# A change to a kernel

A Trainium2 kernel in raw Bass. Each change is traced through the code before it is run; then its result is given, and at the end why.

## The inputs

From the reference program:

~~~python
kernel_name = 'mk_gnn_ffn_d4_gnn_r32_e4e3f5'
~~~

The reference program's inputs, by name, type and shape:

~~~text
x: float32 [625, 768]
src: int32 [20000]
dst: int32 [20000]
edge_type_3: int32 [20000]
L0_gnn_W1s: float32 [768, 768]
L0_gnn_b1s: float32 [768]
L0_gnn_W1d: float32 [768, 768]
L0_gnn_b1d: float32 [768]
L0_gnn_attn1: float32 [8, 96]
L0_gnn_ln1_w: float32 [768]
L0_gnn_ln1_b: float32 [768]
L0_gnn_Wos: float32 [768, 768]
L0_gnn_bos: float32 [768]
L0_gnn_Wod: float32 [768, 768]
L0_gnn_bod: float32 [768]
L0_gnn_attno: float32 [1, 768]
L0_gnn_lno_w: float32 [768]
L0_gnn_lno_b: float32 [768]
L0_ffn_ln_w: float32 [768]
L0_ffn_w_router: float32 [768, 16]
L0_ffn_wi: float32 [16, 768, 96]
L0_ffn_wo: float32 [16, 96, 768]
L1_gnn_W1: float32 [1024, 768]
L1_gnn_att_src1: float32 [8, 128]
L1_gnn_att_dst1: float32 [8, 128]
L1_gnn_b1: float32 [1024]
L1_gnn_W2: float32 [768, 1024]
L1_gnn_att_src2: float32 [1, 768]
L1_gnn_att_dst2: float32 [1, 768]
L1_gnn_b2: float32 [768]
L1_ffn_w1: float32 [96, 768]
L1_ffn_b1: float32 [96]
L1_ffn_alpha_w1: float32 [96]
L1_ffn_alpha_a1: float32 [768]
L1_ffn_w2: float32 [768, 96]
L1_ffn_b2: float32 [768]
L1_ffn_alpha_w2: float32 [768]
L1_ffn_alpha_a2: float32 [96]
L2_gnn_W1: float32 [3, 768, 768]
L2_gnn_q1: float32 [768, 4]
L2_gnn_k1: float32 [768, 4]
L2_gnn_b1: float32 [768]
L2_gnn_W2: float32 [3, 768, 768]
L2_gnn_q2: float32 [768, 1]
L2_gnn_k2: float32 [768, 1]
L2_gnn_b2: float32 [768]
L2_ffn_gate_w: float32 [32, 768]
L2_ffn_W1: float32 [32, 768, 64]
L2_ffn_b1: float32 [32, 64]
L2_ffn_W2: float32 [32, 64, 64]
L2_ffn_b2: float32 [32, 64]
L2_ffn_W3: float32 [32, 64, 256]
L2_ffn_b3: float32 [32, 256]
L2_ffn_Wl: float32 [32, 256, 768]
L2_ffn_bl: float32 [32, 768]
L3_gnn_W1: float32 [768, 768]
L3_gnn_b1: float32 [768]
L3_gnn_W2: float32 [768, 768]
L3_gnn_b2: float32 [768]
L3_ffn_router_w: float32 [768, 8]
L3_ffn_w_gate: float32 [8, 768, 768]
L3_ffn_w_up: float32 [8, 768, 768]
L3_ffn_w_down: float32 [8, 768, 768]
L3_ffn_ws_gate: float32 [768, 96]
L3_ffn_ws_up: float32 [768, 96]
L3_ffn_ws_down: float32 [96, 768]
L3_ffn_sg_w: float32 [768, 1]
L3_ffn_sg_b: float32 [1]
~~~

## The kernel

This version passes the check below. Parts that the changes do not touch are left out, as marked.

~~~python
from contextlib import ExitStack, contextmanager
import concourse.bass as bass
from concourse import mybir
ALU = mybir.AluOpType
ACT = mybir.ActivationFunctionType
F32 = mybir.dt.float32
F16 = mybir.dt.float16
BF16 = mybir.dt.bfloat16
I32 = mybir.dt.int32
U32 = mybir.dt.uint32
AX_X = mybir.AxisListType.X
P = 128
NODES = 625
T = (NODES + P - 1) // P
NP = T * P
# ... lines 16 to 19 left out
ET = 160
# ... lines 21 to 25 left out
    def __init__(self, sem, credit=CREDIT):
        self.sem, self.base = sem, credit
    def at(self, n):
        return self.base + n
    def close(self, n):
        self.base += n
class Steps:
    def __init__(self, engine, counter):
        self.engine, self.counter, self.first, self.k = engine, counter, counter.base, 0
    def then(self, instruction):
        instruction.then_inc(self.counter.sem, 1)
        self.k += 1
        self.engine.wait_ge(self.counter.sem, self.first + self.k)
    def mark(self, instruction):
        instruction.then_inc(self.counter.sem, 1)
        self.k += 1
        return self.first + self.k
# ... lines 43 to 47 left out
    def loop(self, start, end, per):
        self.done()
        base = self.counter.base
        with self.engine.Fori(start, end) as i:
            self.first, self.k = base + (i - start) * per, 0
            yield i
            assert self.k == per, (self.k, per)
        self.first, self.k = base + (end - start) * per, 0
# ... lines 56 to 73 left out
def scratch(nc, m, ctx):
    m.stage += 1
    stage = m.stage
    return lambda name, shape, dt: ctx.enter_context(nc.sbuf_tensor(f"{name}_{stage}", shape, dt))
def setup(nc, m, g, one):
    x, src, dst, etype = (g[k] for k in ("x", "src", "dst", "edge_type_3"))
# ... lines 80 to 85 left out
    m.after = one("after", [P, P], F32)
# ... lines 87 to 89 left out
    m.HT = one("HT", [P, KD, NP], F32)
    m.eps5 = one("eps5", [P, 1], F32)
    m.eps6 = one("eps6", [P, 1], F32)
    m.from_row = one("from_row", [P, ET], U32)
    m.to_row = one("to_row", [P, ET], U32)
# ... lines 95 to 98 left out
    m.rank = one("rank", [P, 32], F32)
    m.zero = one("zero", [P, 1], F32)
    m.part = one("part", [P, 1], F32)
    m.stats = one("row_stats", [P, T, 2, 6], F32)
    with ExitStack() as ctx:
        sb = scratch(nc, m, ctx)
        iota = sb("iota", [P, NP], I32)
        part = sb("part", [P, 1], I32)
        iota_f = sb("iota_f", [P, NP], F32)
        part_f = sb("part_f", [P, 1], F32)
        ends = sb("ends", [P, 3, ET], I32)
# ... lines 110 to 196 left out
    def close(self):
        n = len(self.relations)
        self.loads[0].close(16 * ((n + 1) // 2)), self.loads[1].close(16 * (n // 2))
        self.logs.close(n), self.logged.close(n), self.ready.close(n), self.stored.close(16 * n)
def normalise(nc, m, src, dst, eps, scale=None, shift=None, turned=None, ahead=None, onto=None, known=False):
    with ExitStack() as ctx:
        sb = scratch(nc, m, ctx)
# ... lines 204 to 208 left out
        var_ready, dev_ready, ready, params = (m.c[k] for k in ("variance_ready", "deviation_ready", "rows_ready", "params"))
        with nc.Block(no_gpsimd_drain=True) as block:
            @block.sync
            def _(sp):
                if scale is not None:
                    sp.dma_start(affine[:, 0], scale.partition_broadcast(P)).then_inc(params.sem, 16)
                    sp.dma_start(affine[:, 1], shift.partition_broadcast(P)).then_inc(params.sem, 16)
# ... lines 216 to 266 left out
        ins = nc.vector.bn_stats(m.stats[:, t, h], rows[:, t, h * 384:(h + 1) * 384])
    return ins
def turn_rows(nc, m, pe, rows):
    ready, turned, saved = m.c["rows_ready"], m.c["transposed"], m.c["columns_ready"]
    nk = rows.shape[2] // P
    for t in range(T):
        pe.wait_ge(ready.sem, ready.at(t + 1))
        pe.wait_ge(saved.sem, saved.at(t - 1))
# ... lines 275 to 278 left out
def save_turned(nc, m, act, columns):
    turned, saved = m.c["transposed"], m.c["columns_ready"]
    nk = columns.shape[1]
    for t in range(T):
        act.wait_ge(turned.sem, turned.at(t + 1))
        for k0 in range(0, nk, 4):
            n = min(4, nk - k0)
            src = m.psum[:, 2 * (t % 2) + k0 // 4, 0:n * P].rearrange("p (k c) -> p k c", k=n)
            ins = nc.scalar.activation(columns[:, k0:k0 + n, t * P:(t + 1) * P], src, ACT.Copy)
        ins.then_inc(saved.sem, 1)
# ... lines 289 to 291 left out
    def __init__(self, key, turned, vectors, r=P, own=False, factor=1.0):
        self.key, self.turned, self.r, self.own, self.factor = key, turned, r, own, factor
        self.vectors = [v if len(v.shape) == 2 else v.rearrange("(f o) -> f o", o=1) for v in vectors]
# ... lines 295 to 297 left out
def score_vectors(g, stage):
    flat = lambda a: a.rearrange("h c -> (h c)")
    scored = lambda k: ScoreVectors(f"L2_{k}", [g[f"L2_gnn_W{k}_turned"][r] for r in range(3)], [g[f"L2_gnn_k{k}"], g[f"L2_gnn_q{k}"]])
    if stage == "edges_1":
        return [ScoreVectors("L0_2", [g["L0_gnn_Wos_turned"], g["L0_gnn_Wod_turned"]], [flat(g["L0_gnn_attno"])], factor=0.2), scored(2)]
    made = [ScoreVectors(f"L1_{k}", [g[f"L1_gnn_W{k}"]], [flat(g[f"L1_gnn_att_src{k}"]), flat(g[f"L1_gnn_att_dst{k}"])], own=(k == 1))
            for k in (1, 2)]
    return made + [scored(1)]
class Merger:
    BANK = 7
# ... lines 308 to 311 left out
        self.coef = {v.key: sb(f"vectors_{v.key}", [v.r, v.chunks, v.n], F32) for v in groups}
# ... lines 313 to 318 left out
    def load_vectors(self, sp):
        for v in self.groups:
            at = 0
            for vector in v.vectors:
                with self.nc.allow_non_contiguous_dma("a few thousand numbers"):
                    sp.dma_start(self.coef[v.key][:, :, at:at + vector.shape[1]], vector.rearrange("(j r) n -> r j n", r=v.r)).then_inc(self.coef_in.sem, 16)
# ... lines 325 to 332 left out
    def pieces(self, first, last):
        made = [piece for n in range(first, last) for piece in [(n, k) for k in range(self.items[n][0].kk)] + [None] * 3]
# ... lines 335 to 338 left out
    def product(self, pe, n, k):
        v, _ = self.items[n]
        at = sum(u.kk * u.columns for u, _ in self.items[:n]) + k * v.columns
        if n == 0 and k == 0:
            pe.wait_ge(self.coef_in.sem, self.coef_in.at(16 * self.loads))
        if k == 0:
            pe.wait_ge(self.turned_in.sem, self.turned_in.at(16 * sum(u.chunks for u, _ in self.items[:n + 1])))
# ... lines 346 to 351 left out
    def empty_bank(self, dve):
        dve.wait_ge(self.ready.sem, self.ready.at(len(self.items)))
        at = 0
        for v, k in self.items:
            src = self.m.psum[:, self.BANK, at:at + v.kk * v.columns].rearrange("p (k n) -> p k n", k=v.kk)
            self.nc.vector.tensor_scalar(self.m.merged[v.key][:, k], src, v.factor, None, ALU.mult)
            at += v.kk * v.columns
    def close(self):
        self.coef_in.close(16 * self.loads), self.turned_in.close(16 * self.chunks_loaded), self.ready.close(len(self.items))
class Job:
    def __init__(self, weights, rows, bias=None, scale=None, merged=None, vector=None, heads=0, scores=None, order="p n -> p n", sizes={}, bias_by=None,
                 to_dram=None):
        self.weights, self.rows, self.bias, self.scale, self.merged = weights, rows, bias, scale, merged
        self.scores, self.order, self.sizes, self.vector, self.heads = scores, order, sizes, vector, heads
        self.bias_by, self.to_dram = bias_by, to_dram
class Projection:
    def __init__(self, nc, m, sb, jobs, loads=()):
# ... lines 369 to 381 left out
    def load(self, sp, j):
        job, c = self.jobs[j], self.counters[j % 2]
        sp.dma_start(self.weights[:, j % 2, :, 0:self.width], job.weights.rearrange("(k p) f -> p k f", p=P)).then_inc(c.sem, 16)
        if job.bias is not None:
            sp.dma_start(self.bias[:, j % 2], job.bias.partition_broadcast(P)).then_inc(c.sem, 16)
    def start(self, sp):
        for to, source in self.loads:
            sp.dma_start(to, source).then_inc(self.m.c["coef_loaded"].sem, 16)
# ... lines 390 to 392 left out
    def clear_tables(self, sp):
        m = self.m
        sp.wait_ge(m.c["floor_ready"].sem, m.c["floor_ready"].at(1))
        for table, filled in ((m.grid, m.zeros), (m.grid1[0], m.floor), (m.grid1[1], m.floor), (m.tokens, m.zeros)):
            table = table.rearrange("(p r) h -> p (r h)", p=P)
            n = max(n for n in range(1, filled.shape[1] + 1) if table.shape[1] % n == 0)
            for k in range(0, table.shape[1], 8 * n):
                to = table[:, k:min(k + 8 * n, table.shape[1])].rearrange("p (r n) -> p r n", n=n)
                sp.dma_start(to, filled[:, 0:n].unsqueeze(1).to_broadcast(list(to.shape))).then_inc(m.c["zeros_out"].sem, 16)
                m.clearing += 1
    def run(self, columns, logs=None, clear=False):
# ... lines 404 to 417 left out
        used, ready, saved, placed, coef_in, stored = (m.c[k] for k in names)
# ... lines 419 to 421 left out
        with nc.Block(no_gpsimd_drain=True) as block:
            @block.sync
            def _(sp):
# ... lines 425 to 429 left out
                for j in range(2, J):
                    sp.wait_ge(used.sem, used.at(j - 1))
                    sp.wait_ge(saved.sem, saved.at((j - 1) * T))
                    self.load(sp, j)
                for j, job in enumerate(jobs):
                    if job.to_dram is not None:
                        for t in range(T):
                            sp.wait_ge(saved.sem, saved.at(j * T + t + 1))
                            sp.dma_start(job.to_dram[t * P:(t + 1) * P], job.rows[:, t]).then_inc(stored.sem, 16)
# ... lines 439 to 448 left out
            def _(pe):
                for j in range(J):
                    pe.wait_ge(load[j % 2].sem, load[j % 2].at(per * (j // 2 + 1)))
                    if extra:
                        pe.wait_ge(placed.sem, placed.at(j + 1))
                    for t in range(T):
                        u = j * T + t
                        pe.wait_ge(saved.sem, saved.at(u - 1))
# ... lines 457 to 464 left out
            def _(dve):
                steps = Steps(dve, m.c["dve_step"])
                def place_merged(j):
                    if j >= 2:
                        dve.wait_ge(used.sem, used.at(j - 1))
                    nc.vector.tensor_copy(weights[:, j % 2, :, width:width + extra], jobs[j].merged).then_inc(placed.sem, 1)
                def merge_rows(j, k):
# ... lines 472 to 477 left out
                    if k == kk - 1:
                        dve.sem_inc(placed.sem, 1)
# ... lines 480 to 485 left out
                for j, job in enumerate(jobs):
# ... lines 487 to 494 left out
                    for t in range(T):
# ... lines 496 to 503 left out
                        src = m.psum[:, bank:bank + parts, 0:w]
# ... lines 505 to 511 left out
                        if extra:
                            src = m.psum[:, bank + score_bank, score_at:score_at + extra].rearrange(job.order, **job.sizes)
                            if job.bias_by is not None:
                                ins = nc.vector.tensor_tensor(job.scores(t), src, self.bias_score[:].rearrange(job.order, **job.sizes), ALU.add)
                            else:
                                ins = nc.vector.tensor_copy(job.scores(t), src)
                        ins.then_inc(saved.sem, 1)
# ... lines 519 to 522 left out
            n = (J + 1 - k) // 2
            load[k].close(per * n)
        used.close(J), ready.close(J * T), saved.close(J * T), stored.close(16 * stores)
        coef_in.close(16 * len(self.loads))
        if logs is not None:
# ... lines 528 to 534 stand in the diff
    to_dram = m.to_dram[heads]
    with ExitStack() as ctx:
        sb = scratch(nc, m, ctx)
        low = sb("low", [P, D], F32)
        summed = sb("summed", [P, 2, W], F32)
        work = sb("work", [P, 2, D], F32)
        params = m.c["params"]
        source_rows = sb("source_rows", [P, U, W], F32)
        target_rows = sb("target_rows", [P, U, W], F32)
        score = sb("score", [P, U, heads], F32)
        part = sb("part", [P, 2, heads], F32)
        C = len(passes)
        HOTS = 4
        distance = sb("distance", [P, 2, NP], F16)
        to_hot = sb("to_hot", [P, HOTS, NP], BF16)
        from_hot = sb("from_hot", [P, HOTS, NP], BF16)
# ... lines 551 to 554 left out
        merger = Merger(nc, m, sb, vectors)
        landed = [m.c[f"pair_{j}"] for j in range(U)]
        scored, scattered = m.c["score_ready"], [m.c[k] for k in ("scattered_a", "scattered_b")[:len(grids)]]
        G = len(grids)
        to_ready, from_ready, hots_used, counted, emptied = (
            m.c[k] for k in ("targets_ready", "sources_ready", "onehots_used", "counts_final", "counts_saved"))
        TURNS = ET // U
        H = 2
        strip = work[:, 0, 0:NP]
        logs, logged, log_made, logs_out = (m.c[k] for k in ("logs_ready", "logs_done", "log_made", "logs_out"))
# ... lines 565 to 574 stand in the diff
        EARLY, LATER = 3, (10, 20)
        assert C == 2 or EARLY + len(LATER) == len(merger.items)
        def wide(t):
            return m.psum[:, t, :]
        def narrow(t):
            return m.psum[:, T + t // 4, (t % 4) * P:(t % 4 + 1) * P]
        with nc.Block(no_gpsimd_drain=True) as block:
            @block.gpsimd
# ... lines 583 to 589 stand in the diff
                def scatter(n):
                    pool.wait_ge(scored.sem, scored.at(n + 1))
                    k = n % G
                    if n >= G:
                        pool.wait_ge(scattered[k].sem, scattered[k].at(16 * (n // G)))
                    nc.gpsimd.indirect_dma_start(
                        out=grids[k], out_offset=bass.IndirectOffsetOnAxis(ap=m.cell[:, n:n + 1], axis=0),
                        in_=score[:, n % U], in_offset=None).then_inc(scattered[k].sem, 16)
                if heads > 1:
                    pool.wait_ge(m.c["zeros_out"].sem, m.c["zeros_out"].at(16 * m.clearing))
                for n in range(ET + LAG):
                    if n < ET:
                        gather(n)
                    if n >= LAG:
                        scatter(n - LAG)
                for slot in scattered:
                    pool.wait_ge(slot.sem, slot.at(16 * ET // G))
# ... lines 607 to 620 stand in the diff
                                dve.wait_ge(hots_used.sem, hots_used.at(q - HOTS + 1))
# ... lines 622 to 627 stand in the diff
                                weighed = steps.mark(nc.vector.scalar_tensor_tensor(w, z[:, 0:D], 0.0, low[:], ALU.max, ALU.mult, accum_out=part[:, j % 2]))
                            if j:
                                finish(j - 1, reduced)
                            reduced = weighed
                            if heads > 1:
                                steps.await_(weighed)
                                reduced = steps.mark(nc.vector.tensor_reduce(part[:, j % 2], w.rearrange("p (h c) -> p h c", h=heads),
                                                                             AX_X, ALU.add))
                        finish(U - 1, reduced)
                def finish(j, reduced):
# ... lines 638 to 643 stand in the diff
                    nc.vector.tensor_copy(strip[:, 512:NP], m.psum[:, T + 1, 0:P]).then_inc(strip_saved.sem, 1)
                    nc.vector.tensor_copy(to[:, :, 0:512], m.psum[:, 0:T, :])
                    dve.wait_ge(strip_turned.sem, strip_turned.at(n_pass + 1))
                    nc.vector.tensor_copy(to[:, 0:4, 512:NP], m.psum[:, T, :].rearrange("p (t c) -> p t c", t=4))
                    nc.vector.tensor_copy(to[:, 4, 512:NP], narrow(4)).then_inc(emptied.sem, 1)
                half = TURNS // 2
                turns(0, half, 0)
                save_counts(0, counts)
                dve.wait_ge(emptied.sem, emptied.at(1))
                if C == 2:
                    steps.then(nc.vector.tensor_scalar(log[:], counts[:], 1.0, None, ALU.max))
                    steps.then(nc.vector.tensor_scalar(mask, counts[:], 0.0, MASK, ALU.is_equal, ALU.mult))
                    dve.sem_inc(logs.sem, 1)
                    turns(half, half + 1, 1)
# ... lines 658 to 660 left out
                    turns(half + 1, TURNS, 1)
                    dve.wait_ge(logs_out.sem, logs_out.at(16))
                    save_counts(1, log)
                    merger.empty_bank(dve)
                else:
# ... lines 666 to 674 stand in the diff
                def turns(start, end, n_pass):
                    with act.Fori(start, end) as i:
                        for j in range(U * H):
                            q = H * U * i + j
                            tile = q - n_pass * ET
                            act.wait_ge(far.sem, far.at(2 * q - 2))
                            nc.scalar.activation(distance[:, j % 2], m.iota16[:], ACT.Abs, bias=m.minus_to[:, bass.ds(tile, 1)]).then_inc(far.sem, 1)
                            act.wait_ge(hots_used.sem, hots_used.at(q - HOTS + 1))
                            act.wait_ge(far.sem, far.at(2 * q + 1))
                            nc.scalar.activation(to_hot[:, j % HOTS], distance[:, j % 2], ACT.Relu, bias=m.ones[:, 0:1], scale=-1.0).then_inc(to_ready.sem, 1)
                            act.sem_inc(far.sem, 1)
# ... lines 686 to 690 left out
                else:
                    for e in range(experts):
                        act.wait_ge(combined.sem, combined.at(e + 1))
# ... lines 694 to 696 left out
                        nc.scalar.activation(made[0:HID + 1, e % 2].rearrange("p (c n) -> p c n", c=2), m.psum[0:HID + 1, b:b + 2, 0:384],
                                             ACT.Copy).then_inc(saved.sem, 1)
            @block.tensor
            def _(pe):
# ... lines 701 to 708 left out
                for n_pass in range(C):
                    if n_pass:
                        pe.wait_ge(emptied.sem, emptied.at(n_pass))
# ... lines 712 to 721 left out
                    for part, (start, end) in enumerate(zip(cuts, cuts[1:])):
# ... lines 723 to 725 left out
                        for piece in pieces[part * len(pieces) // parts:(part + 1) * len(pieces) // parts]:
                            if piece is not None:
                                merger.product(pe, *piece)
                    for j in range(HOTS):
                        product(q + ET - HOTS + j, j, last=(j == HOTS - 1))
                    pe.wait_ge(hots_used.sem, hots_used.at(q + ET))
                    pe.sem_inc(counted.sem, 1)
                    pe.wait_ge(strip_saved.sem, strip_saved.at(n_pass + 1))
                    for t in range(T):
                        ins = nc.tensor.transpose(narrow(t), strip[:, t * P:(t + 1) * P], m.ident[:])
# ... lines 736 to 742 stand in the diff
                        if e >= 2:
                            pe.wait_ge(saved.sem, saved.at(e - 1))
                        for c in range(2):
                            for k in range(2):
                                ins = nc.tensor.matmul(m.psum[0:HID + 1, 2 * (e % 2) + c, 0:384], third[:, e % 2, k],
                                                       last[:, e % 2, k, c * 384:(c + 1) * 384], start=(k == 0), stop=(k == 1))
                        ins.then_inc(combined.sem, 1)
            @block.sync
# ... lines 751 to 762 stand in the diff
                    sp.dma_start(m.logs[3].rearrange("(t p) s -> p t s", p=P), log[:]).then_inc(logs_out.sem, 16)
                    sp.wait_ge(counts_out.sem, counts_out.at(16))
                    sp.wait_ge(logs_out.sem, logs_out.at(16))
                else:
                    sp.wait_ge(emptied.sem, emptied.at(2))
                    sp.dma_start(rows(saves[1]), rest).then_inc(counts_out.sem, 16)
                    sp.wait_ge(counts_out.sem, counts_out.at(32))
                    for e in range(experts + 1):
                        if e + 3 in LATER:
                            merger.load_item(sp, EARLY + LATER.index(e + 3))
                        if e < experts:
                            if e >= 2:
                                sp.wait_ge(combined.sem, combined.at(e - 1))
                            p, half = divmod(e, 2)
                            sp.dma_start(third[:, e % 2].rearrange("p k f -> p (k f)"),
                                         g["L2_ffn_W3"][p, :, half * 2 * (HID + 1):(half + 1) * 2 * (HID + 1)]).then_inc(given[e % 2].sem, 16)
                            sp.dma_start(last[:, e % 2].rearrange("p k f -> p (k f)"),
                                         g["L2_ffn_Wl"][p, :, half * 2 * D:(half + 1) * 2 * D]).then_inc(given[e % 2].sem, 16)
                        if e:
                            sp.wait_ge(saved.sem, saved.at(e))
# ... lines 783 to 790 stand in the diff
        to_ready.close(C * ET), from_ready.close(C * ET), hots_used.close(C * ET), counted.close(C), strip_saved.close(C), strip_turned.close(C), emptied.close(2)
        counts_out.close(16 if C == 2 else 32), merger.close()
# ... lines 793 to 799 stand in the diff
                c.close(16 * experts // 2)
        if heads > 1:
            m.c["zeros_out"].close(16 * m.clearing)
def attend(nc, m, relations, heads, width, values, out, grids=None, broad=None, near=None, logs=(), late=None, bias=None, onto=None, columns=None, ahead=None):
    R, Hn = relations, heads
# ... lines 805 to 811 left out
    with ExitStack() as ctx:
        sb = scratch(nc, m, ctx)
        log = sb("log_t", [P, 2, R, NP], F32)
        G = 0 if grids is None else len(grids)
# ... lines 816 to 823 left out
        row = sb("row", [P, Hn * width], F32) if bias is not None else None
        params, out_turned, out_saved = m.c["params"], m.c["transposed"], m.c["columns_ready"]
        nk = Hn * width // P
        AFTER = 5
        with nc.Block(no_gpsimd_drain=True) as block:
            @block.sync
            def _(sp):
                for t in range(T):
# ... lines 832 to 839 left out
                    for k in range(G):
                        sp.dma_start(cells[k][:, t % 2], grids[k].rearrange("(d s) h -> d s h", s=NP)[rows]).then_inc(c.sem, 16)
                    if bias is not None and t == 0:
                        sp.dma_start(row[:], bias.partition_broadcast(P)).then_inc(params.sem, 16)
                    if late is not None and t == 2:
                        sp.dma_start(m.counts[late].rearrange("(t p) s -> p t s", p=P), m.HT[:, 0:T]).then_inc(m.c["counts_out"].sem, 16)
# ... lines 846 to 861 left out
            def _(dve):
                steps = Steps(dve, m.c["dve_step"])
                def scores(t, h):
# ... lines 865 to 880 left out
                    for r in range(R):
                        part = cells[0][:, t % 2, :, h] if G else total[:, s, r]
# ... lines 883 to 894 left out
                def save(t, h):
# ... lines 896 to 905 left out
                    if parts == 1:
                        src, dst = m.psum[:, 4 + 2 * s, 0:w], out[:, t, h * w:(h + 1) * w]
                    else:
                        src = m.psum[:, 4 + 2 * s:6 + 2 * s, 0:w]
                        dst = out[:, t, 0:width].rearrange("p (c w) -> p c w", c=parts)
                    if bias is None:
                        nc.vector.tensor_scalar(dst, src, share[:, s, 1:2], None, ALU.mult).then_inc(o_saved.sem, 1)
# ... lines 913 to 915 left out
                    added = row[:, h * w:(h + 1) * w] if parts == 1 else row[:].rearrange("p (c w) -> p c w", c=parts)
                    nc.vector.scalar_tensor_tensor(dst, src, share[:, s, 1:2], added, ALU.mult, ALU.add).then_inc(o_saved.sem, 1)
# ... lines 918 to 1026 left out
        U = T * Hn
# ... lines 1028 to 1037 left out
def elu_rows(nc, m, rows, bias=None, plus=None, turned=None, ahead=None):
    e_ready, e_done, params, ready = (m.c[k] for k in ("elu_ready", "elu_done", "params", "rows_ready"))
    with ExitStack() as ctx:
        sb = scratch(nc, m, ctx)
        low = sb("low_part", [P, T, D], F32)
        row = sb("row", [P, D], F32)
        with nc.Block(no_gpsimd_drain=True) as block:
            @block.sync
            def _(sp):
                if bias is not None:
                    sp.dma_start(row[:], bias.partition_broadcast(P)).then_inc(params.sem, 16)
# ... lines 1049 to 1085 left out
def gat_v2_block(nc, m, g):
    with ExitStack() as ctx:
        sb = scratch(nc, m, ctx)
# ... lines 1089 to 1095 left out
        for layer, (heads, names) in enumerate(((8, ("W1s", "b1s", "W1d", "b1d", "attn1")), (1, ("Wos", "bos", "Wod", "bod", "attno")))):
            attn = g["L0_gnn_" + names[4]]
            with ExitStack() as inner:
                sb1 = scratch(nc, m, inner)
                fs = sb1("fs", [P, T, D + heads], F32)
                coef = sb1("attn_row", [P, D], F32)
                loads = ((coef[:], attn.rearrange("h c -> (h c)").partition_broadcast(P)),)
                with ExitStack() as products:
                    sb2 = scratch(nc, m, products)
                    fd = sb2("fd", [P, T, D + heads], F32)
                    jobs = [Job(g["L0_gnn_" + w], rows, bias=g["L0_gnn_" + b], merged=m.merged["L0_2"][:, k] if layer else None, vector=coef, heads=heads,
                                scores=lambda t, rows=rows: rows[:, t, D:D + heads], bias_by=coef, to_dram=dram)
                            for k, (w, b, rows, dram) in enumerate(((names[0], names[1], fs, m.from_dram[heads]), (names[2], names[3], fd, m.to_dram[heads])))]
                    projection = Projection(nc, m, sb2, jobs, loads)
                    before(projection)
# ... lines 1111 to 1117 stand in the diff
def first_largest(nc, steps, values, work, top, chosen, rank):
    n = values.shape[2]
    shape = [P, T, n]
    ranks = rank[:, 0:n].unsqueeze(1).to_broadcast(shape)
    steps.then(nc.vector.tensor_reduce(top[:, :, 0], values, AX_X, ALU.max))
    steps.then(nc.vector.tensor_tensor(work, values, top[:, :, 0:1].to_broadcast(shape), ALU.is_lt))
    steps.then(nc.vector.scalar_tensor_tensor(work, work, float(n), ranks, ALU.mult, ALU.add))
    steps.then(nc.vector.tensor_reduce(top[:, :, 1], work, AX_X, ALU.min))
    steps.then(nc.vector.tensor_tensor(chosen, ranks, top[:, :, 1:2].to_broadcast(shape), ALU.is_equal))
def switch_block(nc, m, g):
    E, F, CAP = 16, 96, 64
    normalise(nc, m, m.X, m.H, m.eps5)
    with ExitStack() as ctx:
        sb = scratch(nc, m, ctx)
# ... lines 1132 to 1140 left out
        params, v_ready, d_ready, ready = (m.c[k] for k in ("params", "variance_ready", "deviation_ready", "rows_ready"))
        with ExitStack() as inner:
            sb2 = scratch(nc, m, inner)
            row = sb2("ln_w", [P, D], F32)
# ... lines 1145 to 1147 left out
            with nc.Block(no_gpsimd_drain=True) as block:
                @block.sync
                def _(sp):
                    sp.dma_start(row[:], g["L0_ffn_ln_w"].partition_broadcast(P)).then_inc(params.sem, 16)
# ... lines 1152 to 1155 left out
                def _(dve):
# ... lines 1157 to 1164 left out
                    for t in range(T):
                        nc.vector.scalar_tensor_tensor(N[:, t], m.H[:, t], dev[:, t:t + 1], row[:], ALU.mult, ALU.mult).then_inc(ready.sem, 1)
# ... lines 1167 to 1177 left out
        with ExitStack() as inner:
            sb2 = scratch(nc, m, inner)
            work, chosen, power, kept, place = (sb2(k, [P, T, E], F32) for k in ("work", "chosen", "power", "kept", "place"))
            start = sb2("start", [P, E], F32)
            node = sb2("node", [P, T], F32)
# ... lines 1183 to 1228 left out
def switch_experts(nc, m, N, chance, passed, send, fetch, wi, wo, E, F, CAP):
# ... lines 1230 to 1237 left out
    with ExitStack() as ctx:
        sb = scratch(nc, m, ctx)
# ... lines 1240 to 1242 left out
        made = sb("made_rows", [P, 2, D], F32)
# ... lines 1244 to 1246 left out
        with nc.Block(no_gpsimd_drain=True) as block:
            @block.gpsimd
            def _(pool):
# ... lines 1250 to 1255 left out
                for q in range(Q):
                    pool.wait_ge(y_saved.sem, y_saved.at(q + 1))
                    pool.sem_inc(m.c["waited"].sem, 1)
                    pool.dma_start(m.made[q * P:(q + 1) * P], made[:, q % 2]).then_inc(y_out[q % 2].sem, 16)
# ... lines 1260 to 1262 left out
                for t in range(T):
                    nc.gpsimd.indirect_dma_start(
                        out=got[:, t], out_offset=None, in_=m.made[0:E * CAP],
                        in_offset=bass.IndirectOffsetOnAxis(ap=fetch[:, t:t + 1], axis=0)).then_inc(fetched[t].sem, 16)
# ... lines 1267 to 1324 left out
            def _(dve):
# ... lines 1326 to 1331 left out
                def save_made(q):
# ... lines 1333 to 1336 left out
                    nc.vector.tensor_copy(two(made[:, q % 2]), m.psum[:, b:b + 2, 0:384]).then_inc(y_saved.sem, 1)
# ... lines 1338 to 1366 left out
def spread(nc, m, rows, n, broad):
# ... lines 1368 to 1370 left out
    with ExitStack() as ctx:
        sb = scratch(nc, m, ctx)
# ... lines 1373 to 1378 left out
        with nc.Block(no_gpsimd_drain=True) as block:
# ... lines 1380 to 1383 left out
            def _(dve):
# ... lines 1385 to 1393 left out
                nc.vector.tensor_copy(pick[:], chosen[:].unsqueeze(2).to_broadcast([K, n, P])).then_inc(picked.sem, 1)
# ... lines 1395 to 1428 left out
        sb = scratch(nc, m, ctx)
# ... lines 1430 to 1454 left out
    ins = nc.vector.tensor_scalar(out[1], out[0], -ROUND, None, ALU.add)
    return ins
def quant_block(nc, m, g):
    F = 96
    normalise(nc, m, m.X, m.H, m.eps5, known=True)
    with ExitStack() as ctx:
        sb = scratch(nc, m, ctx)
# ... lines 1462 to 1479 left out
        params, ready, saved, h_ready, h_done, s_ready, s_done = (
# ... lines 1481 to 1567 left out
def rgat_block(nc, m, g):
    R = 3
    for layer, heads in ((1, 4), (2, 1)):
        W = g[f"L2_gnn_W{layer}"]
# ... lines 1572 to 1594 left out
        sb = scratch(nc, m, ctx)
# ... lines 1596 to 1643 left out
def deep_experts_block(nc, m, g):
    E, HID = 32, 64
    PAIRS = E // 2
    gates_dram = m.gates32
    with ExitStack() as ctx:
        sb = scratch(nc, m, ctx)
# ... lines 1650 to 1657 left out
        def load_small(sp, p, s):
            for h in range(2):
                half = slice(h * HID, (h + 1) * HID)
                sp.dma_start(w2[half, s, half], g["L2_ffn_W2"][bass.ds(p, 1), half].rearrange("o p f -> (o p) f")).then_inc(small[s].sem, 16)
                sp.dma_start(gate[half, s], gates_dram[bass.ds(2 * p + h, 1)].to_broadcast([HID, NP])).then_inc(small[s].sem, 16)
        def load_combined(sp, p):
            for h in range(2):
                to = merged[h * HID:(h + 1) * HID, bass.ds(p, 1)].rearrange("r o d -> r (o d)")
# ... lines 1666 to 1681 left out
        params, mix_in = m.c["params"], m.c["rows_loaded"]
# ... lines 1683 to 1806 left out
def gcn_block(nc, m, g):
    with ExitStack() as ctx:
        sb = scratch(nc, m, ctx)
# ... lines 1810 to 1813 left out
        row = sb("row", [P, 2, D], F32)
        params, ready, v_ready, d_ready = (m.c[k] for k in ("params", "rows_ready", "variance_ready", "deviation_ready"))
# ... lines 1816 to 1847 left out
        for layer in (1, 2):
# ... lines 1849 to 1893 left out
def route_two(nc, m, g, logits, E, mix, share1, share2, alpha, send, fetch, plan, weights):
# ... lines 1895 to 1897 left out
    with ExitStack() as ctx:
        sb = scratch(nc, m, ctx)
        work, first, second, prob, chosen, place = (sb(k, shape, F32) for k in ("work", "first", "second", "prob", "chosen", "place"))
# ... lines 1901 to 1905 left out
        tiles, ends, base = (sb(k, [P, E], F32) for k in ("tiles", "ends", "base"))
# ... lines 1907 to 1979 left out
                act.wait_ge(m.c["params"].sem, m.c["params"].at(16))
# ... lines 1981 to 1992 left out
def gated_experts_block(nc, m, g, out):
    E, HS = 8, 96
    NT = tiles_bound(E)
    with ExitStack() as ctx:
        sb = scratch(nc, m, ctx)
# ... lines 1998 to 2011 left out
        with ExitStack() as inner:
            got = scratch(nc, m, inner)("got", [P, T, 2, D], F32)
            fetched, added, stored = ([m.c[f"pair_{t}"] for t in range(T)], m.c["rows_ready"], m.c["stored"])
            with nc.Block(no_gpsimd_drain=True) as block:
                @block.gpsimd
                def _(pool):
                    for t in range(T):
                        for k in range(2):
                            nc.gpsimd.indirect_dma_start(
                                out=got[:, t, k], out_offset=None, in_=m.made,
                                in_offset=bass.IndirectOffsetOnAxis(ap=fetch[:, k, t:t + 1], axis=0)).then_inc(fetched[t].sem, 16)
                @block.vector
                def _(dve):
                    steps = Steps(dve, m.c["dve_step"])
                    for t in range(T):
# ... lines 2027 to 2029 left out
                        dve.sem_inc(added.sem, 1)
                    steps.done()
                @block.sync
                def _(sp):
                    for t in range(T):
                        sp.wait_ge(added.sem, added.at(t + 1))
# ... lines 2036 to 2042 left out
def load_expert(sp, g, name, to, plan, i, counter):
# ... lines 2044 to 2046 left out
    sp.dma_start(to[:].rearrange("p k f -> p (k f)"), source, cond=new).then_inc(counter.sem, 16)
def send_and_share(nc, m, g, send, alpha, HS):
    params, g_ready, s_ready, p_ready, d_ready, d_done = (
        m.c[k] for k in ("params", "hidden_ready", "hidden_done", "hidden_used", "second_ready", "second_done"))
    sent = m.c["sent"]
    with ExitStack() as ctx:
        sb = scratch(nc, m, ctx)
# ... lines 2054 to 2104 left out
def expert_tiles(nc, m, g, plan, NT, weights_of_tile):
# ... lines 2106 to 2111 left out
    with ExitStack() as ctx:
        sb = scratch(nc, m, ctx)
# ... lines 2114 to 2118 left out
        made = sb("made_rows", [P, D], F32)
        two = lambda v: v.rearrange("p (c n) -> p c n", c=2)
        with nc.Block(no_gpsimd_drain=True) as block:
            @block.sync
            def _(sp):
# ... lines 2124 to 2126 left out
                def load_rows(i):
                    sp.dma_start(rows[:], m.tokens[bass.ds(i * P, P)]).then_inc(x_in.sem, 16)
# ... lines 2129 to 2194 left out
            def _(dve):
# ... lines 2196 to 2198 left out
                def save_made(i):
                    dve.wait_ge(down_done.sem, down_done.at(i + 1))
                    dve.wait_ge(y_out.sem, y_out.at(16 * i))
                    nc.vector.tensor_copy(two(made[:]), m.psum[:, 4:6, 0:384]).then_inc(y_saved.sem, 1)
# ... lines 2203 to 2215 left out
            def _(pool):
                with pool.Fori(0, NT) as i:
                    pool.wait_ge(y_saved.sem, y_saved.at(i + 1))
                    pool.sem_inc(waited.sem, 1)
                    pool.dma_start(m.made[bass.ds(i * P, P)], made[:]).then_inc(y_out.sem, 16)
# ... lines 2221 to 2227 left out
def gnn_ffn_kernel(nc, g, out):
    m = Memory()
    m.stage = 0
    with ExitStack() as ctx:
        m.c = {name: Counter(ctx.enter_context(nc.semaphore(name))) for name in COUNTERS}
        m.c |= {name: Counter(ctx.enter_context(nc.semaphore(name)), 0) for name in POOL_DMA_COUNTERS}
        m.psum = ctx.enter_context(nc.psum_tensor("psum", [P, 8, 512], F32))
# ... lines 2235 to 2239 left out
        m.from_dram = {h: nc.dram_tensor(f"from_rows_{h}", (NP, D + h), F32).ap() for h in (8, 1)}
        m.to_dram = {h: nc.dram_tensor(f"to_rows_{h}", (NP, D + h), F32).ap() for h in (8, 1)}
        m.gates32 = nc.dram_tensor("gates_32", (32, NP), F32).ap()
        m.tokens = nc.dram_tensor("tokens", ((tiles_bound(8) + 1) * P, D), F32).ap()
        m.made = nc.dram_tensor("made", (tiles_bound(8) * P, D), F32).ap()
        m.combined = nc.dram_tensor("combined", (32, 65, D), F32).ap()
# ... lines 2246 to 2249 left out
def host_layout(inputs):
    import numpy as np
    laid = {name: np.asarray(a) for name, a in inputs.items()}
    for name in ("src", "dst", "edge_type_3"):
# ... lines 2254 to 2259 stand in the diff
    laid["L0_ffn_wi"] = laid["L0_ffn_wi"].transpose(1, 0, 2).reshape(D, -1)
    laid["L2_ffn_W1"] = laid["L2_ffn_W1"].reshape(16, 2, KD, P, 64).transpose(0, 3, 2, 1, 4).reshape(16, P, -1)
    laid["L2_ffn_W2"] = laid["L2_ffn_W2"].reshape(16, P, 64)
    w3 = np.concatenate([laid["L2_ffn_W3"].transpose(0, 2, 1), laid.pop("L2_ffn_b3")[:, :, None]], axis=2)
    laid["L2_ffn_W3"] = w3.reshape(16, 2, 2, P, 65).transpose(0, 3, 1, 2, 4).reshape(16, P, -1)
    laid["L2_ffn_Wl"] = laid["L2_ffn_Wl"].reshape(16, 2, 2, P, D).transpose(0, 3, 1, 2, 4).reshape(16, P, -1)
    for name in ("L2_ffn_b1", "L2_ffn_b2"):
        laid[name] = laid[name].reshape(16, P).T
    laid["L3_ffn_router_w"] = np.concatenate([laid["L3_ffn_router_w"], laid.pop("L3_ffn_sg_w")], axis=1)
    for name in ("L3_ffn_w_gate", "L3_ffn_w_up", "L3_ffn_w_down"):
        laid[name] = laid[name].reshape(8, KD, P, D).transpose(0, 2, 1, 3).reshape(8, P, -1)
    laid = {name: np.ascontiguousarray(a) for name, a in laid.items()}
# ... lines 2272 to 2284 left out
~~~

## The check

Each version is built for the chip and then run in the instruction-level simulator with its race detector on. The run must end, and the outputs must be finite and agree with the reference within bounds. A version can fail by a data race, a semaphore race, a deadlock, NaN or inf, wrong values, a read of memory that it has not written, or a refusal by the build. The simulator fills memory that was never written with NaN and refuses most reads of bytes that still belong to an earlier tile.

## Change 1, to the kernel above

~~~diff
--- before.py
+++ after.py
@@ -528,7 +528,7 @@
             logs.close()
         if extra:
             placed.close(J)
-def edge_scores(nc, m, g, coef, heads, grids, passes, saves, vectors, spare):
+def edge_scores(nc, m, g, coef, heads, grids, passes, saves, vectors, spare, held):
     W = D + heads
     U = 8
     from_dram = m.from_dram[heads]
@@ -565,10 +565,17 @@
         experts, HID = 32, 64
         given, kept = (m.c["streamed_a"], m.c["streamed_b"]), (m.c["gate_rows_a"], m.c["gate_rows_b"])
         combined, saved = m.c["mixed"], m.c["mixed_saved"]
+        MADE = [n for n in range(ET // 2, ET) if n % U in (2, 6)] if C == 1 else []
+        ends_in, placed, sources_made = m.c["rows_loaded"], m.c["gate_ready"], m.c["up_ready"]
+        source_sums = m.psum[:].rearrange("p b n -> p (b n)")[:, 4 * 512:4 * 512 + W]
         if C == 1:
             last = m.HT[:].rearrange("p k n -> p (k n)")[:, 0:4 * D].rearrange("p (s k d) -> p s k d", s=2, k=2)
             free = counts[:].rearrange("p t s -> p (t s)")
             made = free[:, 0:2 * D].rearrange("p (s d) -> p s d", s=2)
+            ends = (sb("ends", [P, 11, P], I32), from_hot[:].rearrange("p s n -> p (s n)").bitcast(I32).rearrange("p (k e) -> p k e", e=P))
+            end = distance[:, 0, 0:P]
+            node = sb("node", [P, T], F32)
+            place = m.HT[:, T].rearrange("p (t e) -> p t e", t=T)
             third = free[:, 2 * D:2 * D + 4 * (HID + 1)].rearrange("p (s k f) -> p s k f", s=2, k=2)
         strip_saved, strip_turned = m.c["strip_saved"], m.c["strip_turned"]
         LAG = 5
@@ -583,7 +590,7 @@
             def _(pool):
                 def gather(n):
                     j = n % U
-                    for to, table, row in ((source_rows, from_dram, m.from_row), (target_rows, to_dram, m.to_row)):
+                    for to, table, row in ((source_rows, from_dram, m.from_row), (target_rows, to_dram, m.to_row))[1 if n in MADE else 0:]:
                         nc.gpsimd.indirect_dma_start(
                             out=to[:, j], out_offset=None, in_=table,
                             in_offset=bass.IndirectOffsetOnAxis(ap=row[:, n:n + 1], axis=0)).then_inc(landed[j].sem, 16)
@@ -607,14 +614,24 @@
             @block.vector
             def _(dve):
                 steps = Steps(dve, m.c["dve_step"])
-                def turns(start, end, n_pass=None):
-                    with steps.loop(start, end, (3 if heads > 1 else 2) * U) as i:
+                def place_sources(batch, k):
+                    steps.then(nc.vector.tensor_scalar(end, ends[batch][:, k].rearrange("p o e -> p (o e)"), 0.0, None, ALU.max))
+                    nc.vector.tensor_tensor(place, end.unsqueeze(1).to_broadcast([P, T, P]), node[:].unsqueeze(2).to_broadcast([P, T, P]),
+                                            ALU.is_equal).then_inc(placed.sem, 1)
+                def turns(start, stop, n_pass=None, batch=0):
+                    made = C == 1 and n_pass is None
+                    with steps.loop(start, stop, (3 if heads > 1 else 2) * U + (2 if made else 0)) as i:
                         reduced = None
                         for j in range(U):
                             z, w = summed[:, j % 2], work[:, j % 2]
-                            dve.wait_ge(landed[j].sem, landed[j].at(32 * i + 32))
+                            if made and j in (2, 6):
+                                dve.wait_ge(landed[j].sem, landed[j].at(16 * i + 16 * TURNS // 2 + 16))
+                                dve.wait_ge(sources_made.sem, sources_made.at(2 * i - TURNS + (1 if j == 2 else 2)))
+                            else:
+                                dve.wait_ge(landed[j].sem, landed[j].at(32 * i + 32))
                             dve.wait_ge(scored.sem, scored.at(U * i + j - 1))
-                            added = steps.mark(nc.vector.tensor_tensor(z, source_rows[:, j], target_rows[:, j], ALU.add))
+                            sources = source_sums if made and j in (2, 6) else source_rows[:, j]
+                            added = steps.mark(nc.vector.tensor_tensor(z, sources, target_rows[:, j], ALU.add))
                             for c in range(0 if n_pass is None else H):
                                 q = H * (U * i + j) + c
                                 tile = q - n_pass * ET
@@ -622,6 +639,8 @@
                                 nc.vector.tensor_scalar(from_hot[:, (H * j + c) % HOTS], m.iota16[:], m.counted[:, passes[n_pass], bass.ds(tile, 1)],
                                                         None, ALU.is_equal).then_inc(from_ready.sem, 1)
                             steps.await_(added)
+                            if made and j in (2, 6):
+                                place_sources(batch, bass.ds(2 * i - TURNS - 11 * batch + (1 if j == 2 else 2), 1))
                             if heads > 1:
                                 weighed = steps.mark(nc.vector.scalar_tensor_tensor(w, z[:, 0:D], 0.0, low[:], ALU.max, ALU.mult))
                             else:
@@ -638,6 +657,8 @@
                     steps.await_(reduced)
                     nc.vector.tensor_tensor(score[:, j], part[:, j % 2], summed[:, j % 2, D:W], ALU.add).then_inc(scored.sem, 1)
                 steps.then(nc.vector.tensor_scalar(low[:], coef[:], 0.8, None, ALU.mult))
+                if C == 1:
+                    steps.then(nc.vector.tensor_scalar(node[:], m.rank[:, 0:T], float(P), m.part[:, 0:1], ALU.mult, ALU.add))
                 def save_counts(n_pass, to):
                     dve.wait_ge(counted.sem, counted.at(n_pass + 1))
                     nc.vector.tensor_copy(strip[:, 0:512], m.psum[:, T, :])
@@ -666,9 +687,13 @@
                     dve.wait_ge(params.sem, params.at(32))
                     steps.then(nc.vector.tensor_tensor(rest, rest, first_type[:], ALU.subtract))
                     nc.vector.tensor_tensor(rest, rest, counts[:], ALU.subtract).then_inc(emptied.sem, 1)
-                    turns(half, TURNS - 2)
+                    dve.wait_ge(ends_in.sem, ends_in.at(16))
+                    place_sources(0, slice(0, 1))
+                    turns(half, half + 5)
+                    dve.wait_ge(ends_in.sem, ends_in.at(32))
+                    turns(half + 5, TURNS - 2, batch=1)
                     merger.empty_bank(dve)
-                    turns(TURNS - 2, TURNS)
+                    turns(TURNS - 2, TURNS, batch=1)
                 steps.done()
             @block.scalar
             def _(act):
@@ -736,7 +761,15 @@
                     ins.then_inc(strip_turned.sem, 1)
                 if C == 1:
                     pe.wait_ge(emptied.sem, emptied.at(1))
+                    def sum_sources(k):
+                        pe.wait_ge(placed.sem, placed.at(k + 1))
+                        for c, (lo, hi) in enumerate(((0, 512), (512, W))):
+                            for t in range(T):
+                                ins = nc.tensor.matmul(m.psum[:, 4 + c, 0:hi - lo], place[:, t], held[:, t, lo:hi], start=(t == 0), stop=(t == T - 1))
+                        ins.then_inc(sources_made.sem, 1)
                     for e in range(experts):
+                        for k in range(len(MADE) * e // experts, len(MADE) * (e + 1) // experts):
+                            sum_sources(k)
                         if e in LATER:
                             merger.item(pe, EARLY + LATER.index(e))
                         pe.wait_ge(given[e % 2].sem, given[e % 2].at(32 * (e // 2 + 1)))
@@ -751,12 +784,15 @@
             def _(sp):
                 rows = lambda k: m.counts[k].rearrange("(t p) s -> p t s", p=P)
                 if C == 1:
+                    sp.dma_start(ends[0][:], g["src_turned"][MADE[0]:MADE[10] + 1:4].partition_broadcast(P)).then_inc(ends_in.sem, 16)
                     sp.dma_start(rest, rows(3)).then_inc(params.sem, 16)
                     sp.dma_start(first_type, rows(0)).then_inc(params.sem, 16)
                 merger.load_vectors(sp)
                 for n in range(len(merger.items) if C == 2 else EARLY):
                     merger.load_item(sp, n)
                 sp.wait_ge(emptied.sem, emptied.at(1))
+                if C == 1:
+                    sp.dma_start(ends[1][:, 0:9], g["src_turned"][MADE[11]:ET:4].partition_broadcast(P)).then_inc(ends_in.sem, 16)
                 sp.dma_start(rows(saves[0]), counts[:]).then_inc(counts_out.sem, 16)
                 if C == 2:
                     sp.wait_ge(log_made.sem, log_made.at(1))
@@ -783,8 +819,8 @@
                             sp.dma_start(m.combined[e - 1], made[0:HID + 1, (e - 1) % 2]).then_inc(kept[(e - 1) % 2].sem, 16)
                     for slot in kept:
                         sp.wait_ge(slot.sem, slot.at(16 * experts // 2))
-        for c in landed:
-            c.close(32 * TURNS)
+        for j, c in enumerate(landed):
+            c.close(32 * TURNS - 16 * sum(n % U == j for n in MADE))
         for c in scattered:
             c.close(16 * ET // G)
         scored.close(ET), far.close(2 * C * ET)
@@ -793,7 +829,7 @@
         if C == 2:
             logs.close(1), logged.close(1), log_made.close(1), logs_out.close(16)
         else:
-            params.close(32), combined.close(experts), saved.close(experts)
+            params.close(32), combined.close(experts), saved.close(experts), ends_in.close(32), placed.close(len(MADE) + 1), sources_made.close(len(MADE))
             for c in given:
                 c.close(32 * experts // 2)
             for c in kept:
@@ -1111,7 +1147,7 @@
                     projection.run(m.HT, clear=(layer == 0))
                 grids = [m.grid] if heads == 8 else m.grid1
                 passes, saves = ((0, 1), (3, 0)) if layer == 0 else ((2,), (1, 2))
-                edge_scores(nc, m, g, coef, heads, grids, passes, saves, score_vectors(g, f"edges_{layer + 1}"), out)
+                edge_scores(nc, m, g, coef, heads, grids, passes, saves, score_vectors(g, f"edges_{layer + 1}"), out, fs)
                 attend(nc, m, 1, heads, D // heads, [fs], out, grids=grids, logs=(3,), late=0 if layer == 0 else None)
         elu_rows(nc, m, out)
         normalise(nc, m, out, m.H, m.eps5, g["L0_gnn_lno_w"], g["L0_gnn_lno_b"], onto=m.X)
@@ -2254,6 +2290,7 @@
         padded = np.full((ET * P,), -1, dtype=laid[name].dtype)
         padded[:EDGES] = laid[name]
         laid[name] = padded.reshape(P, ET)
+    laid["src_turned"] = laid["src"].T
     laid["L2_ffn_gate_w"] = laid["L2_ffn_gate_w"].T
     for name in ("L0_gnn_Wos", "L0_gnn_Wod", "L1_gnn_W1", "L1_gnn_W2", "L2_gnn_W1", "L2_gnn_W2"):
         laid[name + "_turned"] = np.swapaxes(laid[name], -1, -2)
~~~

### Trace

1. The diff in order.
 - `edge_scores` gains `held`; both layers pass `fs`.
 - Setup adds `MADE`; counters `rows_loaded`, `gate_ready`, `up_ready`; PSUM view `source_sums` (banks 4 and 5); `ends` (a new tile, and a bitcast of `from_hot`); `end` (in `distance`); `node`; `place` (`m.HT[:, T]`).
 - `gather` skips the source DMA for n in `MADE`.
 - DVE: `place_sources`, `turns` with two more steps per trip, `node` made once, second half split into batches.
 - PE: `sum_sources` before expert e.
 - SP: two loads of `src_turned`, both incrementing `ends_in`.
 - Closes change; the host adds `src_turned`.

2. Indices. ET = 160, U = 8, TURNS = 20, half = 10. `MADE` is 82, 86, ..., 158: 20 entries. `MADE[0]:MADE[10]+1:4` is 82..122, 11 rows; `MADE[11]:ET:4` is 126..158, 9 rows. The host array is [160, 128], so the broadcast loads are [P, 11, P] and [P, 9, P], int32 into int32. `from_hot` has 4*640 bf16 = 1280 int32, which is 10 rows of 128; the load fills 9.

3. Do the `landed` counts match? For j = 2 or 6 the first ten turns add 32 each, 320 in all, then 16 each. The wait at i = 10 is 160+160+16 = 336; at i = 19 it is 304+176 = 480. The close is 640 - 160 = 480. Other slots keep 32 per turn. These agree.

4. Step count. With heads = 1 each trip marks `added` and `weighed` eight times, 16, and `place_sources` uses `steps.then` twice: 18 = 2*U + 2. The `assert self.k == per` holds. `end` in `place_sources` stays bound to the tile, with or without the renaming of the parameter to `stop`.

5. Handshake of `place` and PSUM. The initial call makes `placed` 1; PE sums k = 0 and increments `sources_made`. DVE at i = 10, j = 2 waits for 1, adds, runs `steps.await_(added)`, then places index 1. PE's k = 1 waits `placed.at(2)`, so banks 4 and 5 are overwritten only after their read. `place` and `end` are rewritten only after `sources_made`, which follows the matmuls that read `place`. At i = 14, j = 6, index is 10, the last of batch 0; at i = 15, j = 2, it is 30-20-11+1 = 0 of batch 1, row 126, consumed at n = 126. At i = 19, j = 2, index 8 is row 158. Correct.

6. Can PE and DVE deadlock over experts? `sum_sources(k)` waits only for DVE, and DVE waits for gathers, scatter-independent `scored`, and `sources_made`. `merger.empty_bank(dve)` stands before turn 18: it needs the items at experts 10 and 20. By expert 20 PE has done k below int(20*21/32) = 13, which the initial placement and turns 10 to 15 supply. DVE then stops at turn 18 until the item at 20, already issued by PE before k above 15 is needed. No cycle is found.

7. Banks. Experts use 0 to 3, the merger 7, the new sums 4 (512 columns) and 5 (257 columns, W = 769). Bank 5 also held counts and `narrow`; PE waits `emptied.at(1)`, incremented by the last DVE copy on a strict FIFO engine. Each matmul stays in one bank. DVE has one PSUM tensor input. Legal.

8. Reused SBUF. `last` covers HT elements 0 to 3071; `place` begins at 5*640 = 3200. `distance` and `from_hot` are read until `to_ready` and `hots_used` have finished; PE waits `hots_used.at(q + ET)` before `counted`, and DVE waits that. SP waits `emptied.at(1)` before filling `ends[1]`. The omitted definitions of `rest` and `first_type` cannot be checked.

9. Values. `node` is t*128+p, and `fs` row t*P+p is that node, so the one-hot product gives the source row. Node numbers up to 624 are exact in F16. Padding -1 becomes 0.

10. The extra last placement: i = 19, j = 6 gives index 20-11 = 9 in `ends[1]`, a row no DMA writes. It holds one-hot bytes from `from_hot` slot 3, columns 384 to 639, so it is written memory. An odd-column 1.0 reads as 0x3f800000, about 1.07e9, beyond F16, and may store inf in `end`. Comparison with `node` then yields 0, and no matmul uses that `place`. It is a possible inf on the way, dependent on the data and on the conversion.

11. The loads' semaphore. SP issues `ends[0]` with `.then_inc(ends_in.sem, 16)` at the start. Later it issues `ends[1][:, 0:9]` with the same `ends_in.sem`. Between them SP's printed waits are `emptied.at(1)` and whatever `load_item` holds. Does anything show the first load complete before the second is issued? `emptied.at(1)` comes from DVE's `save_counts`; DVE's first `dve.wait_ge(ends_in.sem, ends_in.at(16))` stands after that, after `rest` is computed. So no wait on `ends_in` precedes the second issue.

12. Consequence, unless the waits in `load_item` show the first load complete: value 16 can be met by part of the first load's increments plus part of the second's. The Trainium skill's page on DMA says a semaphore counts engines that finish independently, that completion is not FIFO per issuing engine, and that two DMAs in flight on one semaphore can satisfy an intermediate wait before the earlier has landed. Both loads come from SP, which by itself does not cure it. The wait for 32 is sound; the wait for 16 guards `place_sources(0, ...)` reading `ends[0]`.

13. Is this sharing usual in the printed kernel? `given`, `kept`, `landed`, `load` and `y_out` alternate semaphores per slot; `params.at(32)` waits for the total. `turned_in` has partial waits, but `load_item` is left out, so it neither supports nor refutes.

14. Weighing. Arithmetic, banks and the PE/DVE handshake hold. On the printed waits the intermediate wait on `ends_in` looks ambiguous, and it comes before the possible overflow of step 10. In simulated time the first load most likely lands early, so values would be right, but a race detector judges order. The forecast is a semaphore race at `ends_in.at(16)`, with the late inf the second candidate.

Verdict before the run: it fails with a semaphore race (chance of passing: 27 in 100).

### Result

The version produced NaN or inf.

~~~text
NonfiniteError: distance_12 has 30 nonfinite elements, 0.03662109375%
~~~

## Trying a fix

Step 10 found it: `end` lies in `distance`, so `distance_12` and its 30 nonfinite elements fit the last placement, at i = 19, j = 6. That unused call can go. The semaphore race on `ends_in` that steps 11 and 12 suspected is guarded against too.

~~~diff
--- before.py
+++ after.py
@@ -619,7 +619,7 @@
                     nc.vector.tensor_tensor(place, end.unsqueeze(1).to_broadcast([P, T, P]), node[:].unsqueeze(2).to_broadcast([P, T, P]),
                                             ALU.is_equal).then_inc(placed.sem, 1)
-                def turns(start, stop, n_pass=None, batch=0):
+                def turns(start, stop, n_pass=None, batch=0, final=False):
                     made = C == 1 and n_pass is None
-                    with steps.loop(start, stop, (3 if heads > 1 else 2) * U + (2 if made else 0)) as i:
+                    with steps.loop(start, stop, (3 if heads > 1 else 2) * U + ((1 if final else 2) if made else 0)) as i:
                         reduced = None
                         for j in range(U):
@@ -640,5 +640,5 @@
                                                         None, ALU.is_equal).then_inc(from_ready.sem, 1)
                             steps.await_(added)
-                            if made and j in (2, 6):
+                            if made and j in ((2,) if final else (2, 6)):
                                 place_sources(batch, bass.ds(2 * i - TURNS - 11 * batch + (1 if j == 2 else 2), 1))
                             if heads > 1:
@@ -694,5 +694,6 @@
                     turns(half + 5, TURNS - 2, batch=1)
                     merger.empty_bank(dve)
-                    turns(TURNS - 2, TURNS, batch=1)
+                    turns(TURNS - 2, TURNS - 1, batch=1)
+                    turns(TURNS - 1, TURNS, batch=1, final=True)
                 steps.done()
             @block.scalar
@@ -793,4 +794,5 @@
                 sp.wait_ge(emptied.sem, emptied.at(1))
                 if C == 1:
+                    sp.wait_ge(ends_in.sem, ends_in.at(16))
                     sp.dma_start(ends[1][:, 0:9], g["src_turned"][MADE[11]:ET:4].partition_broadcast(P)).then_inc(ends_in.sem, 16)
                 sp.dma_start(rows(saves[0]), counts[:]).then_inc(counts_out.sem, 16)
@@ -830,5 +832,5 @@
             logs.close(1), logged.close(1), log_made.close(1), logs_out.close(16)
         else:
-            params.close(32), combined.close(experts), saved.close(experts), ends_in.close(32), placed.close(len(MADE) + 1), sources_made.close(len(MADE))
+            params.close(32), combined.close(experts), saved.close(experts), ends_in.close(32), placed.close(len(MADE)), sources_made.close(len(MADE))
             for c in given:
                 c.close(32 * experts // 2)
~~~

The initial placement and the 19 that remain make 20, one for each PE sum; `placed` closes at 20 and the last trip counts 17 steps. No placement then reads row 9 of `ends[1]`. The added SP wait orders the second load after the increments that the first DVE wait counts, and the first load depends on nothing in the block, so no deadlock follows. A race in left-out lines that the nonfinite stop hid is the main risk. Chance of passing: 77 in 100.

The patched version passed the check.

The run bears out that dropping the last placement cures the inf; the patched version was not run on a chip. The initial placement and the 19 others still feed all 20 sums, so the change keeps its purpose. SP's new wait gives up little or nothing, since the second `src_turned` load already stands behind `emptied.at(1)`. That hunk was not run alone and no message named a race, so its need under this check is not proven.

## Why change 1 failed

The rule is the code's index arithmetic plus the check's ban on inf on the way: a prefetch made inside a loop also runs in the last trip, 

On a chip the output would not suffer from this: the code issues only 20 `sum_sources`, while 21 placements are made, so the last `place` is never read.

The trace in hindsight. Step 14 went wrong. Step 10 had the index, the unloaded row and the 1.07e9 value, then called the inf "dependent on the data and on the conversion", and step 14 made it "the second candidate". The odds were not counted: one of 128 partitions with an odd source in columns 384 to 639 is enough. If the left-out `m.counted` holds every edge's source, sources spread over 625 nodes make about 25 likely; if it holds those of one edge type in three, about 8. Either way it is near certain.

Steps 11 and 12 read correctly that no wait on `ends_in` precedes the second issue, but they did not settle whether the waits in `load_item` show the first load complete. Step 14 rested the forecast on it. The failing run reported nonfinite elements and no race, and the patched version changes both places at once, so the runs do not show that the check would object to the shared semaphore.

To carry over. When a loop prepares one item ahead, compute its last index against the rows actually loaded, and follow the leftover bits through bitcast and output dtype: a discarded result can still put inf into a checked tile.
